# Event times of the second batch-norm layer's Winograd product (operand sums of the first token pair)

A Trainium2 kernel in Tile, reviewed for correctness before it was run.

## The reference

~~~python
import numpy as np
import jax
import jax.numpy as jnp
def _softmax(x, axis=-1):
    return jax.nn.softmax(x, axis=axis)
def _gelu(x):
    return jax.nn.gelu(x, approximate=True)
def _silu(x):
    return jax.nn.silu(x)
def _sigmoid(x):
    return jax.nn.sigmoid(x)
def _layernorm(x, axis=-1, eps=1e-5):
    m = jnp.mean(x, axis=axis, keepdims=True)
    v = jnp.var(x, axis=axis, keepdims=True)
    return (x - m) / jnp.sqrt(v + eps)
def _scatter_add(tgt, idx, src, axis=0):
    return tgt.at[idx].add(src)
def _segment_sum(src, seg, n):
    return jax.ops.segment_sum(src, seg, n)
kernel_name = 'mk_adj_preln_d4_adj_256_f066d0'
def setup_inputs(seed: int = 0):
    np.random.seed(seed)
    _w = jnp.asarray
    def _rec_inputs():
        import jax
        import jax.numpy as jnp
        _gk = jax.random.key(seed)
        x = -0.000125 + 0.9999 * jax.random.normal(jax.random.fold_in(_gk, 1), (128, 64, 256), jnp.float32)
        _a = jax.random.bernoulli(jax.random.fold_in(_gk, 2), 0.125, (64, 64))
        _a = jnp.logical_or(_a, jnp.swapaxes(_a, -1, -2))
        _a = jnp.logical_or(_a, jnp.eye(64, dtype=bool))
        _af = _a.astype(jnp.float32)
        _af = _af * jax.random.uniform(jax.random.fold_in(_gk, 3), (64, 64), jnp.float32, 0.05, 0.000488281)
        adj = _af
        return x, adj
    x, adj = _rec_inputs()
    def _L0_gnn_setup():
        import jax, jax.numpy as jnp
        import numpy as np
        B, T, D, H = (64, 2048, 256, 256)
        MAX_SKIP = 4
        def _lstm_last(Wih, Whh, bih, bhh, xs):
            N, _, Hd = xs.shape
            bias = bih + bhh
            def step(carry, x_t):
                h, c = carry
                g = x_t @ Wih.T + h @ Whh.T + bias
                i, f, gg, o = jnp.split(g, 4, axis=-1)
                c = jax.nn.sigmoid(f) * c + jax.nn.sigmoid(i) * jnp.tanh(gg)
                h = jax.nn.sigmoid(o) * jnp.tanh(c)
                return ((h, c), None)
            init = (jnp.zeros((N, Hd), xs.dtype), jnp.zeros((N, Hd), xs.dtype))
            (h_last, _), _ = jax.lax.scan(step, init, jnp.swapaxes(xs, 0, 1))
            return h_last
        key = jax.random.key(seed)
        ks = jax.random.split(key, 8)
        s = 0.05
        x = jax.random.normal(ks[0], (B, T, D), jnp.float32)
        adj = jax.random.uniform(ks[1], (T, T), jnp.float32) / T
        Wg0 = jax.random.normal(ks[2], (D, H), jnp.float32) * s
        bg0 = jnp.zeros((H,), jnp.float32)
        Wg1 = jax.random.normal(ks[3], (H, H), jnp.float32) * s
        bg1 = jnp.zeros((H,), jnp.float32)
        Wih = jax.random.normal(ks[4], (MAX_SKIP, 4 * H, H), jnp.float32) * s
        Whh = jax.random.normal(ks[5], (MAX_SKIP, 4 * H, H), jnp.float32) * s
        bih = jax.random.normal(ks[6], (MAX_SKIP, 4 * H), jnp.float32) * s
        bhh = jax.random.normal(ks[7], (MAX_SKIP, 4 * H), jnp.float32) * s
        return dict(x=x, adj=adj, Wg0=Wg0, bg0=bg0, Wg1=Wg1, bg1=bg1, Wih=Wih, Whh=Whh, bih=bih, bhh=bhh)
    _L0_gnn_all = _L0_gnn_setup()
    _L0_gnn_in = {k: v for k, v in _L0_gnn_all.items() if k in ('Wg0', 'bg0', 'Wg1', 'bg1', 'Wih', 'Whh', 'bih', 'bhh', )}
    del _L0_gnn_all
    def _L1_gnn_setup():
        import jax, jax.numpy as jnp
        import numpy as np
        EPS = 1e-05
        def _batchnorm(x, gamma, beta):
            mu = jnp.mean(x, axis=0)
            var = jnp.var(x, axis=0)
            return (x - mu) * jax.lax.rsqrt(var + EPS) * gamma + beta
        key = jax.random.key(seed)
        ks = jax.random.split(key, 4)
        b, n, d, h, o = (32, 2048, 256, 512, 256)
        features = jax.random.normal(ks[0], (b, n, d), dtype=jnp.float32)
        A = jax.random.uniform(ks[1], (n, n), dtype=jnp.float32)
        lim1 = float(np.sqrt(6.0 / (d + h)))
        W1 = jax.random.uniform(ks[2], (h, d), minval=-lim1, maxval=lim1, dtype=jnp.float32)
        b1 = jnp.zeros((h,), jnp.float32)
        lim2 = float(np.sqrt(6.0 / (h + o)))
        W2 = jax.random.uniform(ks[3], (o, h), minval=-lim2, maxval=lim2, dtype=jnp.float32)
        b2 = jnp.zeros((o,), jnp.float32)
        g1 = jnp.ones((h,), jnp.float32)
        be1 = jnp.zeros((h,), jnp.float32)
        g2 = jnp.ones((o,), jnp.float32)
        be2 = jnp.zeros((o,), jnp.float32)
        return {'features': features, 'A': A, 'W1': W1, 'b1': b1, 'g1': g1, 'be1': be1, 'W2': W2, 'b2': b2, 'g2': g2, 'be2': be2}
    _L1_gnn_all = _L1_gnn_setup()
    _L1_gnn_in = {k: v for k, v in _L1_gnn_all.items() if k in ('W1', 'b1', 'g1', 'be1', 'W2', 'b2', 'g2', 'be2', )}
    del _L1_gnn_all
    def _L2_gnn_setup():
        import jax, jax.numpy as jnp
        import numpy as np
        B, J, F_IN, F_OUT = (16384, 17, 256, 256)
        key = jax.random.key(seed)
        k1, k2, k3, k4 = jax.random.split(key, 4)
        gain = 1.414
        bound = gain * np.sqrt(6.0 / (F_IN + F_OUT))
        W = jax.random.uniform(k2, (3, F_IN, F_OUT), dtype=jnp.float32, minval=-bound, maxval=bound)
        stdv = 1.0 / np.sqrt(F_OUT)
        bias = jax.random.uniform(k4, (F_OUT,), dtype=jnp.float32, minval=-stdv, maxval=stdv)
        return {'x': jax.random.normal(k1, (B, J, F_IN), dtype=jnp.float32), 'W': W, 'adj': jax.random.uniform(k3, (J, J), dtype=jnp.float32), 'bias': bias}
    _L2_gnn_all = _L2_gnn_setup()
    _L2_gnn_in = {k: v for k, v in _L2_gnn_all.items() if k in ('W', 'bias', )}
    del _L2_gnn_all
    def _L3_gnn_setup():
        import jax, jax.numpy as jnp
        import numpy as np
        NEG = -1e+30
        key = jax.random.key(seed)
        ks = jax.random.split(key, 4)
        B, T, C = (4, 4096, 256)
        x = jax.random.normal(ks[0], (B, T, C), dtype=jnp.float32)
        adj_mask = jax.random.normal(ks[1], (T, T), dtype=jnp.float32)
        Wqkv = jax.random.normal(ks[2], (C, 3 * C), dtype=jnp.float32) * (1.0 / np.sqrt(C))
        Wo = jax.random.normal(ks[3], (C, C), dtype=jnp.float32) * (1.0 / np.sqrt(C))
        return {'x': x, 'adj_mask': adj_mask, 'Wqkv': Wqkv, 'Wo': Wo}
    _L3_gnn_all = _L3_gnn_setup()
    _L3_gnn_in = {k: v for k, v in _L3_gnn_all.items() if k in ('Wqkv', 'Wo', )}
    del _L3_gnn_all
    return {
        "x": x,
        "adj": adj,
        "L0_gnn_Wg0": _L0_gnn_in["Wg0"],
        "L0_gnn_bg0": _L0_gnn_in["bg0"],
        "L0_gnn_Wg1": _L0_gnn_in["Wg1"],
        "L0_gnn_bg1": _L0_gnn_in["bg1"],
        "L0_gnn_Wih": _L0_gnn_in["Wih"],
        "L0_gnn_Whh": _L0_gnn_in["Whh"],
        "L0_gnn_bih": _L0_gnn_in["bih"],
        "L0_gnn_bhh": _L0_gnn_in["bhh"],
        "L1_gnn_W1": _L1_gnn_in["W1"],
        "L1_gnn_b1": _L1_gnn_in["b1"],
        "L1_gnn_g1": _L1_gnn_in["g1"],
        "L1_gnn_be1": _L1_gnn_in["be1"],
        "L1_gnn_W2": _L1_gnn_in["W2"],
        "L1_gnn_b2": _L1_gnn_in["b2"],
        "L1_gnn_g2": _L1_gnn_in["g2"],
        "L1_gnn_be2": _L1_gnn_in["be2"],
        "L2_gnn_W": _L2_gnn_in["W"],
        "L2_gnn_bias": _L2_gnn_in["bias"],
        "L3_gnn_Wqkv": _L3_gnn_in["Wqkv"],
        "L3_gnn_Wo": _L3_gnn_in["Wo"],
    }
def reference(x, adj, L0_gnn_Wg0, L0_gnn_bg0, L0_gnn_Wg1, L0_gnn_bg1, L0_gnn_Wih, L0_gnn_Whh, L0_gnn_bih, L0_gnn_bhh, L1_gnn_W1, L1_gnn_b1, L1_gnn_g1, L1_gnn_be1, L1_gnn_W2, L1_gnn_b2, L1_gnn_g2, L1_gnn_be2, L2_gnn_W, L2_gnn_bias, L3_gnn_Wqkv, L3_gnn_Wo):
    import jax
    import jax.numpy as jnp
    def _L0_gnn_ref(x, adj, Wg0, bg0, Wg1, bg1, Wih, Whh, bih, bhh):
        import jax, jax.numpy as jnp
        import numpy as np
        B, T, D, H = (64, 2048, 256, 256)
        MAX_SKIP = 4
        def _lstm_last(Wih, Whh, bih, bhh, xs):
            N, _, Hd = xs.shape
            bias = bih + bhh
            def step(carry, x_t):
                h, c = carry
                g = x_t @ Wih.T + h @ Whh.T + bias
                i, f, gg, o = jnp.split(g, 4, axis=-1)
                c = jax.nn.sigmoid(f) * c + jax.nn.sigmoid(i) * jnp.tanh(gg)
                h = jax.nn.sigmoid(o) * jnp.tanh(c)
                return ((h, c), None)
            init = (jnp.zeros((N, Hd), xs.dtype), jnp.zeros((N, Hd), xs.dtype))
            (h_last, _), _ = jax.lax.scan(step, init, jnp.swapaxes(xs, 0, 1))
            return h_last
        h = jax.nn.relu(jnp.einsum('ts,bsh->bth', adj, x @ Wg0 + bg0))
        h = jax.nn.relu(jnp.einsum('ts,bsh->bth', adj, h @ Wg1 + bg1))
        Bv, Tv, Hd = h.shape
        for p in range(1, MAX_SKIP + 1):
            nw = Tv // p
            wins = h[:, :nw * p, :].reshape(Bv * nw, p, Hd)
            last = _lstm_last(Wih[p - 1], Whh[p - 1], bih[p - 1], bhh[p - 1], wins)
            idx = jnp.arange(nw) * p + (p - 1)
            h = h.at[:, idx, :].set(last.reshape(Bv, nw, Hd))
        return h
    def _L1_gnn_ref(features, A, W1, b1, g1, be1, W2, b2, g2, be2):
        import jax, jax.numpy as jnp
        import numpy as np
        EPS = 1e-05
        def _batchnorm(x, gamma, beta):
            mu = jnp.mean(x, axis=0)
            var = jnp.var(x, axis=0)
            return (x - mu) * jax.lax.rsqrt(var + EPS) * gamma + beta
        b, n, d = features.shape
        A_norm = A + jnp.eye(n, dtype=A.dtype)
        deg = jnp.sum(A_norm, axis=0) + jnp.sum(A_norm, axis=1) - jnp.diagonal(A_norm)
        dinv = jax.lax.rsqrt(deg)
        A_hat = A_norm * dinv[:, None] * dinv[None, :]
        agg = jnp.einsum('nm,bmd->bnd', A_hat, features)
        x = agg.reshape(-1, d)
        h = jax.nn.relu(_batchnorm(x @ W1.T + b1, g1, be1))
        out = h @ W2.T + b2
        out = _batchnorm(out, g2, be2)
        return out.reshape(b, n, -1)
    def _L2_gnn_ref(x, W, adj, bias):
        import jax, jax.numpy as jnp
        import numpy as np
        B, J, F_IN, F_OUT = (16384, 17, 256, 256)
        adj_0 = jnp.diag(jnp.diagonal(adj))
        adj_1 = jnp.triu(adj, k=1)
        adj_2 = jnp.tril(adj, k=-1)
        h = jnp.einsum('bjf,kfo->kbjo', x, W)
        out = jnp.einsum('ij,bjo->bio', adj_0, h[0]) + jnp.einsum('ij,bjo->bio', adj_1, h[1]) + jnp.einsum('ij,bjo->bio', adj_2, h[2])
        return out + bias[None, None, :]
    def _L3_gnn_ref(x, adj_mask, Wqkv, Wo):
        import jax, jax.numpy as jnp
        import numpy as np
        NEG = -1e+30
        B, T, C = x.shape
        qkv = x @ Wqkv
        q, k, v = jnp.split(qkv, 3, axis=-1)
        scale = 1.0 / jnp.sqrt(jnp.asarray(C, dtype=x.dtype))
        scores = jnp.einsum('btd,bsd->bts', q, k) * scale + adj_mask
        causal = jnp.tril(jnp.ones((T, T), dtype=bool))
        scores = jnp.where(causal, scores, NEG)
        attn = jax.nn.softmax(scores, axis=-1)
        y = jnp.einsum('bts,bsd->btd', attn, v)
        return y @ Wo
    h = jnp.maximum(_layernorm(x, axis=-1), 0.0)
    x = x + _L0_gnn_ref(h, adj, L0_gnn_Wg0, L0_gnn_bg0, L0_gnn_Wg1, L0_gnn_bg1, L0_gnn_Wih, L0_gnn_Whh, L0_gnn_bih, L0_gnn_bhh)
    h = jnp.maximum(_layernorm(x, axis=-1), 0.0)
    x = x + _L1_gnn_ref(h, adj, L1_gnn_W1, L1_gnn_b1, L1_gnn_g1, L1_gnn_be1, L1_gnn_W2, L1_gnn_b2, L1_gnn_g2, L1_gnn_be2)
    h = jnp.maximum(_layernorm(x, axis=-1), 0.0)
    x = x + _L2_gnn_ref(h, L2_gnn_W, adj, L2_gnn_bias)
    h = jnp.maximum(_layernorm(x, axis=-1), 0.0)
    x = x + _L3_gnn_ref(h, adj, L3_gnn_Wqkv, L3_gnn_Wo)
    return x
~~~

## The kernel before

This version read memory that it had not written, or went out of bounds:

~~~text
RuntimeError: Attempt to read data for sbuf tensor T2_6722 (id: 660) accessed memory that's potentially conflicting with
  - cell_4545 (line 574, id: 460)
  - h_5195 (line 497, id: 514)
  - xt_6358 (line 410, id: 629)
~~~

Parts that the change does not touch are left out, as marked.

~~~python
from contextlib import ExitStack
import concourse.bass as bass
import concourse.tile as tile
from concourse import mybir
from concourse.bass import ts
from concourse.masks import make_identity
from concourse._compat import with_exitstack
F32 = mybir.dt.float32
AF = mybir.ActivationFunctionType
ALU = mybir.AluOpType
AX = mybir.AxisListType
P = 128
EPS = 1e-5
NEG = -1e30
@with_exitstack
def kernel_body(ctx: ExitStack, tc: tile.TileContext, a: dict, out: bass.AP):
    nc = tc.nc
    x = a["x"]
    B, T, D = x.shape
    NT = B * T
    KC = D // P
    SUP = 512
    NS = NT // SUP
    Q = SUP // P
    GRP = 2048
    NG = NT // GRP
    GB = GRP // T
    SG = GRP // SUP
    H1 = a["W1T"].shape[1]
    HC = H1 // P
    NL = a["WihT"].shape[0]
    G4 = a["WihT"].shape[2]
    NM = G4 // P
# ... lines 34 to 38 left out
    const = ctx.enter_context(tc.tile_pool(name="const", bufs=1))
    lns = ctx.enter_context(tc.tile_pool(name="lns", bufs=3))
    dram = ctx.enter_context(tc.tile_pool(name="dram", bufs=1, space=bass.MemoryType.DRAM))
    hpool = ctx.enter_context(tc.tile_pool(name="hpool", bufs=1))
    sums_of = ctx.enter_context(tc.tile_pool(name="sums_of", bufs=1, reuse_waits="tile"))
    lstm = ExitStack()
    lwb = lstm.enter_context(tc.tile_pool(name="lwb", bufs=1))
    def other_end(name, bufs):
        scope = ExitStack()
        return scope, scope.enter_context(tc.tile_pool(name=name, bufs=bufs, side="right"))
# ... lines 49 to 52 left out
    def new_banks(**n):
# ... lines 54 to 56 left out
        for name, bufs in n.items():
            scope = ExitStack()
            banks[name] = scope, scope.enter_context(tc.tile_pool(
                name=name, bufs=bufs, space=bass.MemoryType.PSUM, reuse_waits="tile"))
    def bank(pool="psum"):
        return banks[pool][1].tile([P, 512], F32, tag="ps", name="ps")
    new_banks(psum=8)
    def load_const(name, src, shape, pool=const, queue=nc.sync):
        t = pool.tile(shape, F32, tag=name, name=name)
# ... lines 66 to 73 left out
    ident = const.tile([P, P], F32, tag="ident", name="ident")
    make_identity(nc, ident)
    ones = first.tile([P, P], F32, tag="ones", name="ones")
    nc.gpsimd.memset(ones, 1.0)
    mhalf = const.tile([P, 8], F32, tag="mhalf", name="mhalf")
    nc.gpsimd.memset(mhalf, -0.5)
    eps = const.tile([P, 1], F32, tag="eps", name="eps")
    nc.gpsimd.memset(eps, EPS)
    def block_diag(name, src):
        t = first.tile([P, P], F32, tag=name, name=name)
# ... lines 84 to 90 left out
    warm = const.tile([P, 1], F32, tag="warm", name="warm")
    nc.scalar.activation(warm, mhalf[:, 0:1], AF.Relu)
    con = {}
    def more_constants():
        con["wg1p"] = weight("wg1p", a["Wg1"], first)
        con["wg1"] = first.tile([P, 7, P], F32, tag="wg1", name="wg1")
# ... lines 97 to 104 left out
        con["w1"] = hlast.tile([P, 7, 2, P], F32, tag="w1", name="w1")
# ... lines 106 to 109 left out
    lbias = const.tile([P, NL, NM], F32, tag="lbias", name="lbias")
    rs_col = const.tile([P, 1], F32, tag="rs_col", name="rs_col")
    rsb = first.tile([P, D], F32, tag="rsb", name="rsb")
    rs_row = first.tile([P, P], F32, tag="rs_row", name="rs_row")
    ahT = const.tile([P, P], F32, tag="ahT", name="ahT")
    deg = const.tile([P, 4], F32, tag="deg", name="deg")
    parts = first.tile([P, 4, P], F32, tag="parts", name="parts")
    parts_d = dram.tile([P, 4, P], F32, tag="parts_d", name="parts_d")
# ... lines 118 to 123 left out
    def adjacencies():
        nc.vector.tensor_add(lbias, con["bih"], con["bhh"])
        yield
        scr = first.tile([P, P], F32, tag="scr", name="scr")
# ... lines 128 to 139 left out
    def degrees():
        dd = first.tile([P, P], F32, tag="dd", name="dd")
# ... lines 142 to 159 left out
    def norm_of(pool, src):
        st = pool.tile([P, Q, 6], F32, tag="ln_st", name="ln_st")
        mv = pool.tile([P, Q, 2], F32, tag="ln_mv", name="ln_mv")
        rn = pool.tile([P, 2, Q], F32, tag="ln_rn", name="ln_rn")
# ... lines 164 to 175 left out
    def layernorm_relu(pool, src, tag="ln_h", bufs=None):
        rn = norm_of(pool, src)
        h = pool.tile([P, Q, D], F32, tag=tag, name=tag, bufs=bufs)
        normalize_relu(h, src, rn)
        return h
    def aggregate(pool, h, mT, tag, bufs=None):
        g = pool.tile([P, KC, SUP], F32, tag=tag, name=tag, bufs=bufs)
# ... lines 183 to 195 left out
    hT = [(hpool if g < NG - 1 else hlast).tile([P, KC, GRP], F32, tag=f"hT{g}", name=f"hT{g}")
# ... lines 197 to 214 left out
    OF = (None, A11, A12, S4, A22, S1, S2, S3)
    def load_lstm(src, tag, pool):
        w = pool.tile([P, 7, 4, P], F32, tag=tag, name=tag)
# ... lines 218 to 228 left out
    GATES = (("i", 0, AF.Sigmoid), ("g", 2, AF.Tanh), ("f", 1, AF.Sigmoid), ("o", 3, AF.Sigmoid))
    ROUND, HALF = 10.0, SUP // 2
    with tc.tile_pool(name="pa", bufs=2) as pa, tc.tile_pool(name="pax", bufs=3) as pax:
        events, wih0, made = [], [], []
        def graph_part(s):
# ... lines 234 to 236 left out
            def load():
                v["xt"] = pax.tile([P, Q, D], F32, tag="xt", name="xt")
                for part in ([slice(q, q + 1) for q in range(Q)] if s < 2 else [slice(0, Q)]):
                    nc.sync.dma_start(v["xt"][:, part, :], x_r[s, :, part, :])
            def new_norm():
                v["st"] = pa.tile([P, Q, 6], F32, tag="ln_st", name="ln_st", bufs=3)
                v["mv"] = pa.tile([P, Q, 2], F32, tag="ln_mv", name="ln_mv", bufs=3)
                v["rn"] = pa.tile([P, 2, Q], F32, tag="ln_rn", name="ln_rn", bufs=3)
                v["h"] = pa.tile([P, Q, D], F32, tag="ln_h", name="ln_h")
# ... lines 246 to 258 left out
            def aggregate0(g, h, c):
                if c == 0:
                    v[g] = pa.tile([P, KC, SUP], F32, tag=g, name=g)
# ... lines 262 to 273 left out
            def weighed(k):
                if k == 0:
                    v["h1"] = pa.tile([P, Q, D], F32, tag="h1", name="h1")
# ... lines 277 to 283 left out
            def sums(k):
                if k == 0:
                    v["t"] = pa.tile([P, 4, HALF], F32, tag="t", name="t")
# ... lines 287 to 296 left out
            def begun(o, n, name):
                if name == "c":
                    v["h2"] = pa.tile([P, KC, SUP], F32, tag="h2", name="h2")
# ... lines 300 to 306 left out
            def direct(o):
                p_ = bank()
                if o == 0:
                    v["h2"] = pa.tile([P, KC, SUP], F32, tag="h2", name="h2")
# ... lines 311 to 396 left out
    x1d = [dram.tile([P, Q, D], F32, tag=f"x1d{s}", name=f"x1d{s}") for s in range(NS)]
# ... lines 398 to 405 left out
    class First:
        def __init__(self, s, pool="psum"):
            self.s, self.v, self.pool = s, firsts[s], pool
        def load(self):
            self.v["xt"] = pb[0].tile([P, Q, D], F32, tag="xt", name="xt")
            nc.sync.dma_start(self.v["xt"], x_r[self.s])
        def turn(self, k):
            v = self.v
            if k == 0:
                v["h"] = pb[0].tile([P, Q, D], F32, tag="h", name="h")
# ... lines 416 to 430 left out
        def stats(self, q):
            v = self.v
            if q == 0:
                v["st"] = lns.tile([P, Q, 6], F32, tag="ln_st", name="ln_st")
                v["mv"] = lns.tile([P, Q, 2], F32, tag="ln_mv", name="ln_mv")
                v["rn"] = lns.tile([P, 2, Q], F32, tag="ln_rn", name="ln_rn")
# ... lines 437 to 448 left out
        def agg(self, c):
            v = self.v
            if c == 0:
                v["ag"] = pb[0].tile([P, KC, SUP], F32, tag="ag", name="ag")
# ... lines 453 to 458 left out
    lg = lstm.enter_context(tc.tile_pool(name="lg", bufs=1, reuse_waits="tile"))
    lh1 = lstm.enter_context(tc.tile_pool(name="lh1", bufs=1, reuse_waits="tile"))
    even_state = ExitStack()
    lh0 = even_state.enter_context(tc.tile_pool(name="lh0", bufs=1, reuse_waits="tile"))
# ... lines 463 to 481 left out
    def input_sums(st, j):
        b = [[cols(blk, c, st["p"], j) for c in range(KC)] for blk in st["blk"]]
        t = st["tx"] = []
        for k in range(4):
            t.append(wide(lg.tile([P, 512], F32, tag=f"tx{k}", name="tx")[:, : st["N"]]))
            yield nc.vector.tensor_sub(t[k], *((b[1][0], b[0][0]), (b[1][1], t[0]),
                                               (b[1][1], b[1][0]), (b[0][1], t[1 % len(t)]))[k])
    def state(st, n, h_of_o, last, j):
# ... lines 490 to 495 left out
        if n == 0:
            st["h"] = st["pool"].tile([P, 2, KC, 512], F32, tag="h", name="h")
        nc.vector.tensor_mul(st["h"][:, n, :, : st["N"]], o[:, n, :, : st["N"]],
                             tanh_c[:, n, :, : st["N"]])
    def state_sums(st, engine):
        N = st["N"]
        t = st["th"] = (lh0 if st["pool"] is lh0 else sums_of).tile([P, 3, 512], F32, tag="th", name="th")
# ... lines 503 to 507 left out
    def gate(t0, st, j, l, w, gi, fn):
        N = st["N"]
# ... lines 510 to 528 left out
        def new():
            r["G"] = lg.tile([P, 2, KC, 512], F32, tag="gate", name="gate", bufs=5)
# ... lines 531 to 560 left out
    def step(t0, st, j, last, l, w, short_next):
# ... lines 562 to 571 left out
        if j == 0:
            def new_cell():
                st["c"] = st["pool"].tile([P, 2, KC, 512], F32, tag="cell", name="cell")
# ... lines 575 to 631 left out
    def make_room():
        even_state.close()
        odd_weights.close()
        pb.append(front.enter_context(tc.tile_pool(name="pb", bufs=3, side="right",
                                                   reuse_waits="tile")))
    def ag_sums(i, k, engine=nc.gpsimd):
        (b11, b21), (b12, b22) = ([firsts[2 * i + n]["ag"][:, c, :] for c in range(KC)]
                                  for n in range(2))
        if k == 0:
            if i == 0:
                t = sums_of.tile([P, 3, 512], F32, tag="th", name="T")
# ... lines 643 to 662 left out
                f.agged(c, nc.vector.tensor_copy)
        for when, fn in ((t_load, f.load), (t_turn, turned), (t_stats, stats), (t_relu, relus), (t_agg, aggs)):
            if when:
                at(t + when, fn)
    at(t + 8.4, make_room)
    begin(0, 10.5, 12.5, 12.6, 16.5, 28.3)
    begin(1, 11.5, 18.8, 18.9, 22.7, 30)
    begin(2, 13, 22.9, 23.0, 27.2)
    begin(3, 17, 30.6, 36.1)
    begin(4, 23)
    for k in range(4):
        at(t + 35.3 + 0.1 * k, ag_sums, 0, k, nc.vector)
    for _, _, fn, args in sorted(events, key=lambda e: e[:2]):
        fn(*args)
    lstm.close()
    def bn_coeffs(pool, co, stats, c0, c1, prm, name):
        n = c1 - c0
        mv = pool.tile([P, n, 2], F32, tag=f"{name}mv{c0}", name=f"{name}mv")
        for c in range(n):
            nc.vector.bn_aggr(mv[:, c, :], stats[:, c0 + c, :, :].rearrange("p s k -> p (s k)"))
        scale, shift, v = (co[:, k, c0:c1] for k in range(3))
        nc.vector.tensor_scalar_add(v, mv[:, :, 1], EPS)
        nc.gpsimd.tensor_tensor(v, v, mhalf[:, :n], ALU.pow)
        nc.vector.tensor_mul(scale, v, prm[:, 1, c0:c1])
        nc.vector.tensor_mul(shift, mv[:, :, 0], scale)
        nc.vector.tensor_sub(shift, prm[:, 2, c0:c1], shift)
    def bn_coeffs1(c):
        mv = lns.tile([P, 2], F32, tag=f"bn1mv{c}", name="bn1mv", bufs=1)
        nc.vector.bn_aggr(mv, st1[:, c, :, :].rearrange("p s k -> p (s k)"))
        scale, shift, v = (co1[:, k, c : c + 1] for k in range(3))
        nc.gpsimd.tensor_add(v, mv[:, 1:2], eps)
        nc.gpsimd.tensor_tensor(v, v, mhalf[:, :1], ALU.pow)
        nc.gpsimd.tensor_mul(scale, v, con["bn1"][:, 1, c : c + 1])
        nc.gpsimd.tensor_mul(shift, mv[:, 0:1], scale)
        nc.gpsimd.tensor_sub(shift, con["bn1"][:, 2, c : c + 1], shift)
    co1 = const.tile([P, 3, HC], F32, tag="co1", name="co1")
    co2 = const.tile([P, 3, KC], F32, tag="co2", name="co2")
    spare = ctx.enter_context(tc.tile_pool(name="spare", bufs=1, reuse_waits="tile"))
    hbuf = [spare.tile([P, KC, GRP], F32, tag="hS", name="hS"), *hT]
    with tc.tile_pool(name="pz", bufs=1, reuse_waits="tile") as pz:
        w2 = pz.tile([P, 7, 2, P], F32, tag="w2", name="w2")
        for o in range(2):
            for c in range(2):
                nc.sync.dma_start(w2[:, 2 * o + c], a["W2T"].rearrange(
                    "(k c p) (o m) -> o c p k m", c=2, p=P, m=P)[o, c])
        zb = [pz.tile([P, HC - KC, SUP], F32, tag=f"z{s}", name=f"z{s}") for s in range(NS)]
        st1 = pz.tile([P, HC, NS, 6], F32, tag="st1", name="st1")
        st2 = pz.tile([P, KC, NS, 6], F32, tag="st2", name="st2")
        for k in range(4):
            weight_sum(w2, k)
        new_banks(gates=5, rest=3)
        GATE = 8.7
        B = GATE * (NS - 2)
        events = []
        def at(t, fn, *args):
            events.append((t, len(events), fn, args))
        def half(i, g):
            t0, r = GATE * (2 * i + g), {}
            z = {(n, o): zslot(2 * i + n, 2 * g + o) for n in range(2) for o in range(2)}
            def product(name, j):
                new = name not in r
                if new:
                    r[name] = bank("gates")
                (b11, b21), (b12, b22) = ([firsts[2 * i + n]["ag"][:, c, :] for c in range(KC)]
                                          for n in range(2))
                t1, t2, t4 = firsts[0]["t"]
                x_ = (b11, b21, b22, t4, t1, t2, b12)[j - 1]
                nc.tensor.matmul(r[name], con["w1"][:, OF[j], g, :], x_, start=new,
                                 stop=(name, j) in (("a", 4), ("b", 3), ("c", 2)), skip_group_check=True)
            def evict(n, o, name):
                m = 2 * g + o
                nc.scalar.activation(z[n, o], r[name], AF.Identity, bias=con["bn1"][:, 0, m : m + 1])
            def add(n, o, name):
                nc.vector.tensor_add(z[n, o], z[n, o], r[name])
            def stats(n, o):
                nc.vector.bn_stats(st1[:, 2 * g + o, 2 * i + n, :], z[n, o])
            end = i == NS // 2 - 1
            if end:
                t0 = B + 6.02 * g
            late_a = 6.02 if g else 6.9
            for t, name, j in (((0, "c", 2), (1.72, "a", 1), (2.58, "b", 5), (3.44, "a", 6), (4.3, "b", 3),
                                (5.16, "a", 7), (late_a, "a", 4)) if end else
                               ((0, "c", 2), (1.72, "a", 1), (3.46, "b", 5), (4.32, "a", 6),
                                (6.07, "b", 3), (6.93, "a", 7), (GATE + 0.86, "a", 4))):
                at(t0 + t, product, name, j)
            for t, fn, n, o, name in (((2.6, evict, 0, 0, "a"), (3.3, add, 0, 0, "c"),
                                       (3.45, evict, 1, 1, "b"), (4.35, evict, 1, 0, "a"),
                                       (5.2, add, 1, 0, "b"), (6.02, add, 1, 1, "a"),
                                       (late_a + 0.9, evict, 0, 1, "a")) if end else
                                      ((2.75, evict, 0, 0, "a"), (3.5, add, 0, 0, "c"),
                                       (4.5, evict, 1, 1, "b"), (5.35, evict, 1, 0, "a"),
                                       (7.1, add, 1, 0, "b"), (7.95, add, 1, 1, "a"),
                                       (GATE + 1.9, evict, 0, 1, "a"))):
                at(t0 + t, fn, n, o, name)
            for t, n, o in (((4.0, 0, 0), (7.3, 1, 0), (8.1 - 0.2 * g, 1, 1), (8.6, 0, 1)) if end else
                            ((5.5, 0, 0), (9.0, 1, 0), (9.7, 1, 1), (GATE + 2.9, 0, 1))):
                at(t0 + t, stats, n, o)
            if end:
                at(t0 + (7.9 if g else 7.35), bn_coeffs1, 2 * g)
                at(t0 + 9.2, bn_coeffs1, 2 * g + 1)
        for i in range(NS // 2):
            for g in range(2):
                half(i, g)
            for k, t in enumerate((-4.3, 0.9, 2.2, 3.5) if i else ()):
                at(GATE * 2 * i + t, ag_sums, i, k, nc.vector if i == NS // 2 - 1 else nc.gpsimd)
        for s in range(2, NS):
            f, t0 = First(s, "rest"), GATE * s
            for c in range(KC):
                at(t0 - 2 * GATE + (2.58, 7.8)[c], f.agg, c)
                at(t0 - 2 * GATE + (3.6, 8.8)[c], f.agged, c)
            t2 = t0 - 3 * GATE
            for q in range(Q if s > 2 else 0):
                at(t2 + 7.1 + 0.6 * q, f.relu, q)
            if s <= 3:
                continue
            if s > 4:
                at(t0 - 6 * GATE + 9.2, f.load)
            t1 = t0 - 4 * GATE
            for k in range(2):
                at(t1 + 5.19 + 0.02 * k, f.turn, k)
                at(t1 + 6.3 + 0.6 * k, f.turned, k)
                at(t1 + 7.0 + 1.3 * k, f.added, k)
            at(t1 + 8.3, f.store)
            for q in range(Q):
                at(t2 + (1.7, 2.3, 4.2, 4.8)[q], f.stats, q)
            at(t2 + 5.4, f.root)
        tp, early = [], []
        def second_product(i):
            slot = 1.72
            t0 = B + 10.32 + slot * (7.0 * i - 1.5 if i > 1 else (-1, 5.5)[i])
            tt, banks = {}, {}
            def z(n, c):
                return zslot(2 * i + n, c)
            def relu(n, c, shared=False):
                if shared:
                    nc.vector.tensor_scalar(z(n, c), z(n, c), co1[:, 0, c : c + 1],
                                            co1[:, 1, c : c + 1], op0=ALU.mult, op1=ALU.add)
                    nc.vector.tensor_scalar_max(z(n, c), z(n, c), 0.0)
                else:
                    nc.scalar.activation(z(n, c), z(n, c), AF.Relu, bias=co1[:, 1, c : c + 1],
                                         scale=co1[:, 0, c : c + 1])
            def sum_of(name, k):
                if name == "T1" and k == 0 and i < 2:
                    if i == 0 and not early:
                        e = pb[0].tile([P, Q, D], F32, tag="xt", name="early")
                        early.append(e.rearrange("p (n q) d -> p n (q d)", n=2))
                    return early[0][:, i]
                if name not in tt:
                    tt[name] = tp[0].tile([P, 2, SUP], F32, tag=name, name=name)
                return tt[name][:, k]
            def sums(name, k, engine):
                b11, b21, b12, b22 = (z(n, 2 * k + c) for n in range(2) for c in range(2))
                if name == "T1":
                    engine.tensor_sub(sum_of("T1", k), b12, b11)
                elif name == "T3":
                    engine.tensor_sub(b12, b22, b12)
                elif name == "T2":
                    engine.tensor_add(sum_of("T2", k), b12, b11)
                else:
                    engine.tensor_sub(sum_of("T4", k), b21, sum_of("T2", k))
            def product(name, j, ks=(0, 1)):
                new = name not in banks
                if new:
                    banks[name] = bank("gates" if i % 2 else "rest")
                for k in ks:
                    x_ = (z(0, 2 * k), z(0, 2 * k + 1), z(1, 2 * k + 1), sum_of("T4", k) if j == 4 else None,
                          sum_of("T1", k) if j == 5 else None, sum_of("T2", k) if j == 6 else None,
                          z(1, 2 * k))[j - 1]
                    nc.tensor.matmul(banks[name], w2[:, OF[j], k, :], x_, start=(new and k == 0),
                                     stop=(k == 1), skip_group_check=True)
            def evict(to, o, name):
                nc.scalar.activation(to, banks[name], AF.Identity, bias=con["bn2"][:, 0, o : o + 1])
            def add(to, src, name):
                nc.vector.tensor_add(to, src, banks[name])
            def y(n, o):
                return yslot(2 * i + n, o)
            def stats(n, o):
                nc.vector.bn_stats(st2[:, o, 2 * i + n, :], y(n, o))
            def at(t, fn, *args):
                events.append((t0 + slot * t, len(events), fn, args))
            def at_us(t, fn, *args):
                events.append((B + t, len(events), fn, args))
            if i < 2:
                for t, name, j in (((12.9, "a", 1), (13.76, "b", 5), (14.6, "c", 2)) if i == 0 else
                                   ((15.5, "a", 1), (16.3, "c", 2), (17.2, "b", 5))):
                    at_us(t, product, name, j, (0,))
                for t, n, c in (((11.0, 0, 0), (11.8, 1, 0), (13.0, 0, 1), (17.0, 0, 2), (17.6, 0, 3),
                                 (18.5, 1, 2), (19.3, 1, 3)) if i == 0 else
                                ((14.4, 0, 0), (15.2, 0, 1), (16.0, 1, 0), (20.9, 0, 3), (21.6, 0, 2),
                                 (23.5, 1, 2), (24.3, 1, 1), (25.1, 1, 3))):
                    at_us(t, relu, n, c)
                if i == 0:
                    at_us(17.4, relu, 1, 1, True)
                for t, name, k in (((12.6, "T1", 0), (18.4, "T3", 0), (19.0, "T2", 0), (19.6, "T1", 1),
                                    (20.2, "T3", 1), (20.8, "T2", 1), (21.4, "T4", 0), (22.0, "T4", 1))
                                   if i == 0 else
                                   ((16.7, "T1", 0), (24.9, "T3", 0), (25.5, "T2", 0), (26.1, "T4", 0))):
                    at_us(t, sums, name, k, nc.vector)
                if i == 1:
                    for t, name in ((24.3, "T1"), (25.9, "T3"), (27.2, "T2"), (28.5, "T4")):
                        at_us(t, sums, name, 1, nc.gpsimd)
                for t, name, j in (((18.06, "a", 1), (18.92, "c", 2), (19.78, "b", 5)) if i == 0 else
                                   ((22.4, "c", 2), (23.2, "a", 1), (25.8, "b", 5))):
                    at_us(t, product, name, j, (1,))
                at_us((20.1, 24.2)[i], evict, y(0, 0), 0, "a")
                at_us((20.85, 25.3)[i], add, y(0, 0), y(0, 0), "c")
                at_us((22.6, 26.6)[i], stats, 0, 0)
                at_us((22.1, 26.8)[i], evict, y(1, 1), 1, "b")
                at_us((22.8, 30.1)[i], lambda: evict(sum_of("T2", 0), 0, "a"))
                at(7 if i == 0 else 5, product, "a", 6)
            else:
                for k, (n, c) in enumerate(((0, 1), (0, 3), (0, 0), (0, 2), (1, 0), (1, 2), (1, 1), (1, 3))):
                    at(-4 + 0.5 * k if i == 2 else (-6.3, -5.8, -5.3, -4.4, -3.9, -3.4, -2.4, -1.9)[k],
                       relu, n, c)
                for k, engine in enumerate((nc.vector, nc.gpsimd)):
                    for name, t in (("T1", -0.7 if i == 2 else -2.8), ("T3", 0.1), ("T2", 0.6), ("T4", 1.6)):
                        at(t, sums, name, k, engine)
                for t, name, j in ((0, "c", 2), (1, "a", 1), (3, "b", 5), (5, "a", 6)):
                    at(t, product, name, j)
                at(2.2, evict, y(0, 0), 0, "a")
                at(3.1, add, y(0, 0), y(0, 0), "c")
                at(3.6, stats, 0, 0)
                at(4, evict, y(1, 1), 1, "b")
                at(6, lambda: evict(sum_of("T2", 0), 0, "a"))
            for t, name, j in ((9, "a", 7), (11, "b", 3), (13, "a", 4)):
                at(t, product, name, j)
            at(10, lambda: add(y(1, 1), y(1, 1), "a"))
            at(10.5, stats, 1, 1)
            at(12, lambda: add(y(1, 0), sum_of("T2", 0), "b"))
            at(12.5, stats, 1, 0)
            at(14.2, lambda: evict(y(0, 1), 1, "a"))
            at(15, stats, 0, 1)
        def emit(until):
            now = [e for e in events if e[0] < until]
            events[:] = [e for e in events if e[0] >= until]
            for _, _, fn, args in sorted(now, key=lambda e: e[:2]):
                fn(*args)
        for i in range(NS // 2):
            second_product(i)
        emit(B + 18.0)
        front.close()
        last.close()
        late = ctx.enter_context(tc.tile_pool(name="late", bufs=1, side="right", reuse_waits="tile"))
        adj4 = load_const("adj4", parts_d, [P, 4, P], late)
        adj3, smask = adj4[:, 0:3, :], adj4[:, 3, :]
        wl2 = [weight(f"wl2_{k}", a["W"][k], late) for k in range(3)]
        bl2 = row_bcast("bl2", a["bias"], D, late)
        wqk = late.tile([P, KC, D], F32, tag="wqk", name="wqk")
        aqk = late.tile([P, 7, P], F32, tag="aqk", name="aqk")
        wvo = late.tile([P, KC, D], F32, tag="wvo", name="wvo")
        wqkv = weight("wqkv", a["Wqkv"], late)
        wo = weight("wo", a["Wo"], late)
        with tc.tile_pool(name="tp", bufs=2, reuse_waits="tile") as tp_:
            tp.append(tp_)
            emit(1e9)
        new_banks(psum=8)
        bn_coeffs(lns, co2, st2, 0, KC, con["bn2"], "bn2")
        wT = late.tile([P, 3 * KC, D], F32, tag="wT", name="wT")
        for k in range(3):
            p_ = bank().rearrange("p (d c) -> p d c", d=KC)
            for d in range(KC):
                for c in range(KC):
                    nc.tensor.transpose(p_[:, d, ts(c, P)], wqkv[:, c, ts(k * KC + d, P)], ident)
            nc.scalar.copy(wT[:, k * KC : (k + 1) * KC, :], p_)
        def weight_product(left, right, to):
            p_ = bank().rearrange("p (c m) -> p c m", c=KC)
            for c in range(KC):
                for d in range(KC):
                    nc.tensor.matmul(p_[:, c, :], wT[:, left * KC + d, ts(c, P)], right[:, d, :],
                                     start=(d == 0), stop=(d == KC - 1))
            nc.scalar.copy(to, p_)
        weight_product(0, wT[:, KC : 2 * KC, :], wqk)
        for o in range(2):
            for c in range(2):
                nc.gpsimd.tensor_copy(aqk[:, 2 * o + c, :], wqk[:, c, ts(o, P)])
        weight_sums(aqk)
    PERIOD, HALF = 52.5, SUP // 2
    NP = NS // 2
    with tc.tile_pool(name="pc", bufs=2, reuse_waits="tile") as pc, \
            tc.tile_pool(name="pc1", bufs=1, reuse_waits="tile") as pc1:
        events = []
        def rest(s, at, only_pair, t_T, t_n, t_G, t_W, t_h, t_QH, t_S, t_soft, t_E, t_O, end):
            first_, v = s == 0, {}
            y = [yslot(s, c) for c in range(KC)]
            def two(p_):
                return p_.rearrange("p (q d) -> p q d", q=2)
            def q2s(k):
                return slice(2 * k, 2 * k + 2)
            def load():
                v["x1"] = pc.tile([P, Q, D], F32, tag="x1", name="x1")
                nc.sync.dma_start(v["x1"], x1d[s])
            def affine(c):
                nc.vector.tensor_scalar(y[c], y[c], co2[:, 0, c : c + 1], co2[:, 1, c : c + 1],
                                        op0=ALU.mult, op1=ALU.add)
            def turn(k):
                if k == 0:
                    v["x2"] = pc.tile([P, Q, D], F32, tag="x2", name="x2", bufs=3)
                v["T"] = two(bank())
                for q in range(2):
                    for c in range(KC):
                        nc.tensor.transpose(v["T"][:, q, ts(c, P)], y[c][:, ts(2 * k + q, P)], ident)
            def turned(k):
                nc.vector.tensor_add(v["x2"][:, q2s(k)], v["x1"][:, q2s(k)], v["T"])
            def norm(src, tag, halves, t_rows, t_relu):
                def new():
                    v["st"] = pc.tile([P, Q, 6], F32, tag="ln_st", name="ln_st", bufs=4)
                    v["mv"] = pc.tile([P, Q, 2], F32, tag="ln_mv", name="ln_mv", bufs=4)
                    v["rn"] = pc.tile([P, 2, Q], F32, tag="ln_rn", name="ln_rn", bufs=4)
                    v[tag] = pc.tile([P, Q, D], F32, tag=tag, name=tag)
                def stats(q):
                    nc.vector.bn_stats(v["st"][:, q, :], v[src][:, q, :])
                    nc.vector.bn_aggr(v["mv"][:, q, :], v["st"][:, q, :])
                def root(qs):
                    rn = v["rn"][:, 0, qs]
                    nc.vector.tensor_scalar_add(rn, v["mv"][:, qs, 1], EPS)
                    nc.gpsimd.tensor_tensor(rn, rn, mhalf[:, : qs.stop - qs.start], ALU.pow)
                def shift(qs):
                    nc.vector.scalar_tensor_tensor(v["rn"][:, 1, qs], v["mv"][:, qs, 0], -1.0,
                                                   v["rn"][:, 0, qs], op0=ALU.mult, op1=ALU.mult)
                def relu(q):
                    nc.scalar.activation(v[tag][:, q, :], v[src][:, q, :], AF.Relu,
                                         bias=v["rn"][:, 1, q : q + 1], scale=v["rn"][:, 0, q : q + 1])
                at(t_rows[0] - 0.01, new)
                for q in range(Q):
                    at(t_rows[q // 2] + 0.6 * (q % 2), stats, q)
                for k, qs in enumerate((q2s(0), q2s(1)) if halves else (slice(0, Q),)):
                    at(t_relu[k] - 1.5, root, qs)
                    at(t_relu[k] - 0.1, shift, qs)
                    for q in range(qs.start, qs.stop):
                        at(t_relu[k] + 0.6 * (q - qs.start), relu, q)
            def biased(q):
                nc.gpsimd.tensor_add(v["x2"][:, q, :], v["x2"][:, q, :], bl2)
            def graphs3(c, k):
                if "ag" not in v:
                    v["ag"] = pc.tile([P, KC, 3, SUP], F32, tag="ag3", name="ag3")
                half = [bank()[:, : 6 * T].rearrange("p (q k n) -> p q k n", q=2, k=3)
                        for _ in range(2)]
                for q in range(2):
                    for b in range(2):
                        r = slice(b * T, (b + 1) * T)
                        nc.tensor.matmul(half[b][:, q], v["h2"][r, 2 * k + q, ts(c, P)], adj3[r, :, r],
                                         start=True, stop=True)
                for b in range(2):
                    copy = nc.vector.tensor_copy if b else nc.scalar.copy
                    to = v["ag"][:, c, :, 2 * k * P : (2 * k + 2) * P]
                    copy(to.rearrange("p k (q n) -> p q k n", q=2)[:, :, :, b * T : (b + 1) * T], half[b])
            def weigh(k, q):
                if q == 0:
                    v["W"] = two(bank())
                for n in range(3 * KC):
                    c, m = divmod(n, 3)
                    nc.tensor.matmul(v["W"][:, q, :], v["ag"][:, c, m, ts(2 * k + q, P)],
                                     wl2[m][:, c, :], start=(n == 0), stop=(n == 3 * KC - 1))
            def weighed(k):
                if k == 0:
                    v["x3"] = pc.tile([P, Q, D], F32, tag="x3", name="x3", bufs=4)
                nc.vector.tensor_add(v["x3"][:, q2s(k)], v["x2"][:, q2s(k)], v["W"])
            def h3(c):
                if c == 0:
                    v["h3T"] = pc.tile([P, KC, SUP], F32, tag="h3T", name="h3T")
                p_ = bank()
                for q in range(Q):
                    nc.tensor.transpose(p_[:, ts(q, P)], v["h3"][:, q, ts(c, P)], ident)
                v["h", c] = p_
            def h3_copy(c):
                nc.vector.tensor_copy(v["h3T"][:, c, :], v["h", c])
            def b_(c, n):
                return v["h3T"][:, c, ts(n, HALF)]
            def qsum(k):
                if k == 1:
                    v["t"] = sums_of.tile([P, 3, 512], F32, tag="th", name="tq").rearrange(
                        "p k (n c) -> p (k n) c", c=HALF)
                t = v["t"]
                nc.vector.tensor_sub(t[:, k], *(None, (b_(0, 1), b_(0, 0)), (b_(1, 1), t[:, 1]),
                                                (b_(1, 1), b_(0, 1)), (b_(1, 0), t[:, 2]))[k])
            def c_(o, n):
                return v["qk"][:, o, ts(n, HALF)]
            def qproduct(name, j):
                new = ("q", name) not in v
                if new:
                    v["q", name] = bank()[:, :HALF]
                if "qk" not in v:
                    v["qk"] = pc1.tile([P, KC, SUP], F32, tag="qk", name="qk")
                x_ = (b_(0, 0), b_(1, 0), b_(1, 1), *(v["t"][:, k] for k in (4, 1, 2, 3)))[j - 1]
                nc.tensor.matmul(v["q", name], aqk[:, OF[j], :], x_, start=new,
                                 stop=(name, j) in (("a", 4), ("b", 3), ("c", 2)), skip_group_check=True)
            def qcopy(o, n, name):
                nc.scalar.copy(c_(o, n), v["q", name])
            def qadd(o, n, name):
                nc.vector.tensor_add(c_(o, n), c_(o, n), v["q", name])
            def qdirect(o):
                if o == 0:
                    v["qk"] = pc1.tile([P, KC, SUP], F32, tag="qk", name="qk")
# ... lines 1056 to 1060 left out
            def hv(q):
                if q == 0:
                    v["hw"] = pc.tile([P, Q, D], F32, tag="hw", name="hw")
# ... lines 1064 to 1076 left out
            def masked():
                v["sc"] = pc1.tile([P, Q, P], F32, tag="sc", name="sc")
                nc.vector.scalar_tensor_tensor(v["sc"], v["S"].rearrange("p (q n) -> p q n", q=Q),
                                               D ** -0.5, bcast_q(smask), op0=ALU.mult, op1=ALU.add)
            def largest():
                v["mx"] = pc.tile([P, 3, Q], F32, tag="mx", name="mx")
# ... lines 1083 to 1086 left out
            def turn_e(qs):
                if qs.start == 0:
                    v["eT"] = pc1.tile([P, SUP], F32, tag="eT", name="eT")
# ... lines 1090 to 1184 left out
def kernel(x, adj, L0_gnn_Wg0, L0_gnn_bg0, L0_gnn_Wg1, L0_gnn_bg1, L0_gnn_Wih, L0_gnn_Whh,
# ... lines 1186 to 1207 left out
    for name, v in laid.items():
        v = np.ascontiguousarray(v)
        arrays[f"in_{name}_dram"] = v
        aps[name] = nc.dram_tensor(f"in_{name}_dram", v.shape, mybir.dt.from_np(v.dtype),
                                   kind="ExternalInput").ap()
    out = nc.dram_tensor("out_dram", x.shape, F32, kind="ExternalOutput").ap()
# ... lines 1214 to 1218 left out
~~~

## The change

The second linear layer of the batch-norm GNN block is a seven-product Strassen-Winograd multiply over pairs of 512-token tiles. Every instruction gets a time in an event list, and the sorted list is the program order. The edit issues the second half of the sum T2 for the first pair at 20.5 instead of 20.8. That places it right after T3, on which it depends, and ahead of the product that consumes it.

~~~diff
--- before.py
+++ after.py
@@ -853,9 +853,9 @@
                     at_us(t, relu, n, c)
                 if i == 0:
                     at_us(17.4, relu, 1, 1, True)
                 for t, name, k in (((12.6, "T1", 0), (18.4, "T3", 0), (19.0, "T2", 0), (19.6, "T1", 1),
-                                    (20.2, "T3", 1), (20.8, "T2", 1), (21.4, "T4", 0), (22.0, "T4", 1))
+                                    (20.2, "T3", 1), (20.5, "T2", 1), (21.4, "T4", 0), (22.0, "T4", 1))
                                    if i == 0 else
                                    ((16.7, "T1", 0), (24.9, "T3", 0), (25.5, "T2", 0), (26.1, "T4", 0))):
                     at_us(t, sums, name, k, nc.vector)
                 if i == 1:
~~~

## The check

The check is the build for the chip, then a run in the instruction-level simulator with its race detector on. The run must end, and the outputs must be finite and agree with the reference within bounds. The ways it can end:

A. it passes
B. a data race: two accesses to the same memory (SBUF, PSUM or DRAM) that nothing orders, a PSUM bank conflict among them
C. a semaphore race: a wait that different increments can meet, or an increment or clear that is not ordered with a wait and can change what the wait sees
D. deadlock or hang: instructions wait on each other for ever, whether the build finds the cycle, the simulator stops, or the run times out
E. NaN or inf turns up in an output or on the way
F. wrong values: finite, but they differ from the reference by more than the check allows
G. a read of memory that was never written or still holds another tile's data, or an access out of bounds
H. the build refuses the kernel: no space, an operand or instruction that the hardware rules do not allow, or a check of the builder such as low-precision accumulation
I. the chip stops the program with an error

## The review, before the run

NT = 8192, so NS = 16, B = 8.7 · 14 = 121.8, and there are eight pairs. Times below are relative to B. Sorted times are program order, and Tile then keeps the data dependences of that order.

**The edited place.** For i = 0, t0 = 10.32 − 1.72 = 8.6. `at(7 if i == 0 else 5, product, "a", 6)` therefore falls at 20.64 and reads both halves of T2. Half 1 was written at 20.8, which explains the reported read. It is now written at 20.5, after T3 half 1 (20.2) has turned z(1,2) into b22 − b12. T2 = T3 + b11 is correct. T4 follows at 21.4 and 22.0. The eviction into T2[0] at 22.8 comes after all readers of that half.

**Other sums.** For i = 1, t0 = 19.78. T2 is written at 25.5 and 27.2, and product 6 runs at 28.38. T1[1] is written at 24.3 and read at 25.8. T4 is written at 26.1 and 28.5 and read at 42.14. For i ≥ 2 the sums precede their products. No unwritten read was found.

**The `early` tile.** Its accesses at 12.6, 13.76, 16.7 and 17.2 all precede `emit(B + 18.0)` and `front.close()`. Safe.

**PSUM banks.** Pair 0 frees "c" at 20.85, "b" at 29.24 and "a" at 33.02. Pair 2 first writes its banks at 31.82, 33.54 and 36.98. The `tp` tags with bufs=2 also free in order. No slot cycle was found. Evictions of "a" and "b" lie between the right products.

**BN coefficients.** These come at 7.35, 9.2, 13.92 and 15.22, each after its last stats and before the first relu that uses it. Safe.

**Least trusted: where y lives.** `yslot` and `zslot` are not shown, so capacity has to decide.
- All of z is live at once when the first product ends: 16 × 4 × 2 KiB = 128 KiB per partition. `zb` holds 64 KiB.
- hT3 sits in `hlast`, which `last.close()` appears to release. Keeping it beside `late` and `tp` would need about 225 KiB, against roughly 208 KiB usable by the Trainium skill's SBUF page.
- The other 64 KiB of z must then fill hS, hT0, hT1 and hT2 exactly.
- y is read after `pz` closes, so its 64 KiB must be in those same buffers. y must therefore overwrite z.

The regular schedule agrees. y(0,0) and y(1,1) are written at slots 2.2 and 4, once z(0,·) is dead after T4 at 1.6. P1 + P6 is parked in T2[0] because y(1,0) has no room until product 3 at slot 11.

For pair 0, y(0,0) is evicted at 20.1. The only dead z slot then is z(0,0), last read by T2[0] at 19.0. That fits y(0,0) lying on z(0,0), and y(1,1) at 22.1 fits z(0,1), last read at 21.4.

For pair 1, `at_us((20.1, 24.2)[i], evict, y(0, 0), 0, "a")` writes at 24.2, and the add of "c" follows at 25.3. T2[0], which reads b11 = z(0,0), comes only at 25.5.

No other slot of pair 1 helps. z(0,2) is read at 24.3 and 27.2, z(0,1) at 26.1, z(0,3) at 28.5, and z(1,·) later still. Any placement of y inside its own pair destroys a live operand.

T2[0] would then be T3 + P1 + P2 + bias. Products 6 and 4 of tokens 1024–2047 become wrong, and the BN statistics spread part of the error everywhere. Every access is ordered and initialised, so neither the race detector nor the read check would object. Only the comparison would. The escape is a `yslot` that sends this eviction to a freed slot of pair 0.

**Numerics.** Shapes, dtypes and the fp32 Winograd sums are unchanged, and no new NaN source appears. The attention phase after this block is untouched.

Chances: A 23%, B 2%, C 1%, D 3%, E 1%, F 61%, G 6%, H 2%, I 1%.

Forecast: F.

## The result

The version gave wrong values.

~~~text
output 0 (128, 64, 256): relative error 3.089e-01 (under 2e-2 is asked for); farthest at (24, 0, 130): -7.0923333168029785 for 0.559992790222168
~~~

## The repair

A later version passed the same check. Against the failing version:

~~~diff
--- before.py
+++ after.py
@@ -733,19 +733,19 @@
                 m = 2 * g + o
                 nc.scalar.activation(z[n, o], r[name], AF.Identity, bias=con["bn1"][:, 0, m : m + 1])
             def add(n, o, name):
                 nc.vector.tensor_add(z[n, o], z[n, o], r[name])
             def stats(n, o):
                 nc.vector.bn_stats(st1[:, 2 * g + o, 2 * i + n, :], z[n, o])
             end = i == NS // 2 - 1
             if end:
                 t0 = B + 6.02 * g
-            late_a = 6.02 if g else 6.9
+            late_a = 6.1 if g else 6.9
             for t, name, j in (((0, "c", 2), (1.72, "a", 1), (2.58, "b", 5), (3.44, "a", 6), (4.3, "b", 3),
                                 (5.16, "a", 7), (late_a, "a", 4)) if end else
                                ((0, "c", 2), (1.72, "a", 1), (3.46, "b", 5), (4.32, "a", 6),
                                 (6.07, "b", 3), (6.93, "a", 7), (GATE + 0.86, "a", 4))):
                 at(t0 + t, product, name, j)
             for t, fn, n, o, name in (((2.6, evict, 0, 0, "a"), (3.3, add, 0, 0, "c"),
                                        (3.45, evict, 1, 1, "b"), (4.35, evict, 1, 0, "a"),
                                        (5.2, add, 1, 0, "b"), (6.02, add, 1, 1, "a"),
                                        (late_a + 0.9, evict, 0, 1, "a")) if end else
@@ -858,21 +858,21 @@
                                    if i == 0 else
                                    ((16.7, "T1", 0), (24.9, "T3", 0), (25.5, "T2", 0), (26.1, "T4", 0))):
                     at_us(t, sums, name, k, nc.vector)
                 if i == 1:
                     for t, name in ((24.3, "T1"), (25.9, "T3"), (27.2, "T2"), (28.5, "T4")):
                         at_us(t, sums, name, 1, nc.gpsimd)
                 for t, name, j in (((18.06, "a", 1), (18.92, "c", 2), (19.78, "b", 5)) if i == 0 else
                                    ((22.4, "c", 2), (23.2, "a", 1), (25.8, "b", 5))):
                     at_us(t, product, name, j, (1,))
-                at_us((20.1, 24.2)[i], evict, y(0, 0), 0, "a")
-                at_us((20.85, 25.3)[i], add, y(0, 0), y(0, 0), "c")
-                at_us((22.6, 26.6)[i], stats, 0, 0)
+                at_us((20.1, 25.6)[i], evict, y(0, 0), 0, "a")
+                at_us((20.85, 26.2)[i], add, y(0, 0), y(0, 0), "c")
+                at_us((22.6, 26.9)[i], stats, 0, 0)
                 at_us((22.1, 26.8)[i], evict, y(1, 1), 1, "b")
                 at_us((22.8, 30.1)[i], lambda: evict(sum_of("T2", 0), 0, "a"))
                 at(7 if i == 0 else 5, product, "a", 6)
             else:
                 for k, (n, c) in enumerate(((0, 1), (0, 3), (0, 0), (0, 2), (1, 0), (1, 2), (1, 1), (1, 3))):
                     at(-4 + 0.5 * k if i == 2 else (-6.3, -5.8, -5.3, -4.4, -3.9, -3.4, -2.4, -1.9)[k],
                        relu, n, c)
                 for k, engine in enumerate((nc.vector, nc.gpsimd)):
                     for name, t in (("T1", -0.7 if i == 2 else -2.8), ("T3", 0.1), ("T2", 0.6), ("T4", 1.6)):
~~~

## Which parts matter

Each of these was run through the same check:

- only the part of the repair at lines 742 to 742 (from `late_a = 6.02 if g else 6.9`) of the failing version: gave wrong values, as before
- only the part of the repair at lines 867 to 869 (from `at_us((20.1, 24.2)[i], evict, y(0, 0), 0, "a")`) of the failing version: gave wrong values ("output 0 (128, 64, 256): relative error 1.226e-01 (under 2e-2 is asked for); farthest at (124, 45, 30): 3.3410234451293945 for -0.8357247710227966")

## Why

There are two independent faults. Both lie in lines the change did not touch. The change puts T2 half 1 of pair 0 at 20.5, ahead of `product, "a", 6` at 8.6 + 1.72 · 7 = 20.64. The version before had stopped at that unwritten read, so its outputs were never compared.

**Fault 1: y(0,0) of pair 1 is written too early.** `at_us((20.1, 24.2)[i], evict, y(0, 0), 0, "a")` writes at B + 24.2, and the add of "c" follows at 25.3. The sum `(25.5, "T2", 0)` still needs b11 = z(0, 0). `yslot` is left out, so the overlap is inferred from the times:
- The move from 24.2 to 25.6 helps only if the slot has its last read between those times.
- Among pair 1's operands only z(0,0) fits, with T2[0] at 25.5.
- z(0,2) is still read at 27.2, z(0,1) at 26.1 and z(0,3) at 28.5. The four z(1,·) are read by products 7 and 3 later still.
- Pair 0's operands do not fit either. Products 7 and 3 there come at 24.08 and 27.52, and z(0,·) is dead by 22.0.

So T2[0] becomes T3 + P1 + P2 + bias. T4[0] inherits the error, and products 6 and 4 of tiles 2 and 3 are wrong. Pair 0 is safe, because its T2[0] at 19.0 precedes 20.1.

**Fault 2: a tie in the last half of the first product.** For i = 7, g = 1, `late_a = 6.02 if g else 6.9` gives `(late_a, "a", 4)` the same time as `(6.02, add, 1, 1, "a")`. Both are `t0 + 6.02`. Events sort on `e[:2]`, that is on time and then on insertion number, and the product loop is entered first. Product 4 is therefore accumulated into bank "a" before the add. z(1,1), which is zslot(15, 3), receives P5 + P1 + P6 + P7 + P4, where P4 belongs only to z(0,1). `stats(1, 1)` at t0 + 7.9 and `bn_coeffs1(3)` carry the error into that channel chunk for all tokens. For g = 0, product 4 is at 6.9, after the add, and is right.

In both cases Tile orders the accesses faithfully in the order the code issues them. Everything is initialised and ordered, so only the comparison objects.

**What the runs decide.** With lines 867–869 alone repaired, 1.226e-01 remains, farthest at batch 124. With line 742 alone, values stay wrong. Each fault is therefore enough to fail, and both repairs are needed. If a tile is 512 consecutive tokens (the layout line is left out), it holds eight batches. Batch 124 is then tile 15, where fault 2 strikes, and batch 24 of the first message is tile 3, where fault 1 strikes.

**The repair.** `late_a` of 6.1 puts product 4 after the add and still before the eviction at 7.0. The eviction at 25.6 comes after T2[0]. The add moves to 26.2 to stay behind it. The stats, at 26.6, would already be behind both, so that order does not need their move to 26.9. Both are cures of the arithmetic, not silencing of the check.

Not settled: the text of `yslot`, how much of 3.089e-01 each fault contributes, and the exact error with only line 742 repaired.

## On a chip

It would do the same harm on a chip: both orders are the program's own, so the hardware would add P4 into a block of the product that it does not belong to and sum an overwritten operand, with no error raised. This rests on the code, with the place of y(0,0) inferred from the event times.

## The review in hindsight

The letter was right, and so was one of the two causes. The step that decided it was listing the last read of every z slot of pair 1 and comparing it with the eviction: "T2[0], which reads b11 = z(0,0), comes only at 25.5." With `yslot` left out, the elimination "No other slot of pair 1 helps" carried the argument. The repair moved that eviction to just past 25.5.

The real flaw is that the second fault was missed, though `half` is printed. "Sorted times are program order" was taken as complete. The sort key is time and then insertion number, and ties were never looked for. "These come at 7.35, 9.2, 13.92 and 15.22, each after its last stats" and the words that follow checked only that statistics precede coefficients and coefficients precede the relus. It did not ask what bank "a" held when the add feeding those statistics read it. Setting `late_a = 6.02 if g else 6.9` beside `(6.02, add, 1, 1, "a")` and noting that the product loop is entered first would have shown P4 in the bank already.

## What to carry to other kernels

Where instructions are issued from a sorted list of times, look for equal times and settle them by the sort's own tie-break, here the insertion number, above all between a matmul and a read of the bank it accumulates into. Where results are written over operands, list the last read of each operand for every case of the schedule; one case being safe does not cover its neighbour. Such errors can be fully ordered and initialised; the race detector and the read check then pass them, and the comparison is left to find them. When a fix clears an error that stopped the run, unchanged lines may fail next, since they had never been compared.
